# A change to a kernel

A Trainium2 kernel in raw Bass. Each change is traced through the code before it is run; then its result is given, and at the end why.

## The inputs

From the reference program:

~~~python
kernel_name = 'mk_adaln_d1_jaxref_r8_2b9e6b'
~~~

The reference program's inputs, by name, type and shape:

~~~text
L0_attn_x: float32 [16, 512, 128]
L0_attn_ln_g: float32 [128]
L0_attn_ln_b: float32 [128]
L0_attn_Wq: float32 [128, 1024]
L0_attn_Wk: float32 [128, 1024]
L0_attn_Wv: float32 [128, 1024]
L0_attn_Wo: float32 [1024, 128]
L0_ffn_w_gate: float32 [352, 128]
L0_ffn_w_up: float32 [352, 128]
L0_ffn_w_down: float32 [128, 352]
L0_c: float32 [16, 128]
L0_wmod: float32 [128, 768]
~~~

## The kernel

This version passes the check below. Parts that the changes do not touch are left out, as marked.

~~~python
from contextlib import ExitStack
import numpy as np
import concourse.bass as bass
from concourse import mybir
F32 = mybir.dt.float32
I32 = mybir.dt.int32
ALU = mybir.AluOpType
ACT = mybir.ActivationFunctionType
AX_X = mybir.AxisListType.X
P = 128
B = 16
NC = 4
D = 128
H = 16
HP = H // 2
DH = 64
R = 8
# ... lines 18 to 22 left out
SCALE = 0.125
# ... lines 24 to 30 left out
GB_N = 4
G = B // GB_N
T = GB_N * NC
HB = 32
# ... lines 35 to 40 stand in the diff
    eng.sem_inc(passed, 1)
class Chain:
    def __init__(self, eng, sem):
        self.eng, self.sem, self.n, self.base = eng, sem, 0, 0
# ... lines 45 to 48 left out
    def wait(self, n=None):
        self.eng.wait_ge(self.sem, self.base + (self.n if n is None else n))
# ... lines 51 to 53 left out
def make_identity(nc, pool, ident, sem, count, value=1.0):
# ... lines 55 to 58 left out
def bcast(ap, dim, n):
    a = ap.unsqueeze(dim)
    shape = list(a.shape)
    shape[dim] = n
    return a.to_broadcast(shape)
def token_stats(nc, ch, x, raw, mv, done, passed):
    for t in range(NC):
        ch.inc(nc.vector.bn_stats(raw[:, t], x[:, t]))
    wait_apart(ch.eng, ch.sem, ch.base + ch.n, passed)
    for t in range(NC):
        last = nc.vector.bn_aggr(mv[:, t], raw[:, t:t + 1])
    last.then_inc(done, 1)
# ... lines 71 to 74 left out
class HiddenInput:
# ... lines 76 to 79 left out
        at = 0
# ... lines 81 to 95 left out
        at = slice(n * GB_N, (n + 1) * GB_N)
# ... lines 97 to 104 left out
    def vector(self, dve, ch, k, i, passed):
        V, x, md = self.nc.vector, self.x[i], self.md[i]
# ... lines 107 to 118 left out
def front_pass(nc, x, ln_g, ln_b, c, wmod, s_mod, s_c, s_xnt, s_base):
    with ExitStack() as ctx:
        sb = lambda name, shape, dt=F32: ctx.enter_context(nc.sbuf_tensor("f_" + name, shape, dt))
        ps = lambda name, shape: ctx.enter_context(nc.psum_tensor("f_" + name, shape, F32))
        sem = lambda name: ctx.enter_context(nc.semaphore("f_" + name))
        S = 4
# ... lines 125 to 143 left out
        x_in, md_in, saved = ([sem(f"{n}{s}") for s in range(S)] for n in ("x_in", "md_in", "saved"))
        stat_ok, rstd_ok, nm_ok, hat_ok, pool_chain = (
            [sem(f"{n}{k}") for k in range(2)] for n in ("stat_ok", "rstd_ok", "nm_ok", "hat_ok", "pool_chain"))
        nhalf_ok, dve_chain, passed = sem("nhalf_ok"), sem("dve_chain"), sem("passed")
# ... lines 148 to 159 left out
        with nc.Block() as block:
            @block.sync
            def _(sp):
# ... lines 163 to 166 left out
                def store(b, s):
                    sp.wait_ge(evac_ok, b + 1)
                    sp.dma_start(s_xnt[b], xt[s][:]).then_inc(saved[s], 16)
                    sp.dma_start(s_c[b], cm[s][:]).then_inc(saved[s], 16)
                    sp.dma_start(s_base[b], bs[s][:]).then_inc(saved[s], 16)
# ... lines 172 to 193 left out
                for s in range(S):
                    sp.wait_ge(saved[s], STORES * (B // S + 1))
            @block.gpsimd
            def _(pool):
# ... lines 198 to 200 left out
                def rsqrt(b, s, k):
                    wait_apart(pool, stat_ok[k], b + 1, passed)
# ... lines 203 to 213 left out
            def _(act):
# ... lines 215 to 227 left out
                def evacuate(b, s, i):
                    act.wait_ge(saved[s], (b - s) * (STORES // S) + STORES)
# ... lines 230 to 246 left out
            def _(pe):
# ... lines 248 to 273 left out
            def _(dve):
# ... lines 275 to 293 left out
                def make_xn(b, s, product):
                    dve.wait_ge(hat_ok[1], b + 1)
                    scaled = ch.inc(nc.vector.tensor_tensor(ns[s][:], ns[s][:], bcast(lng[:], 1, NC), ALU.mult))
# ... lines 297 to 338 left out
def fp4_blocks(nc, ch, jobs):
    last = {}
    def each(instruction, first=False):
# ... lines 342 to 345 left out
    V = nc.vector
# ... lines 347 to 354 left out
    for k, (v, amax, scale, inv, step, done) in enumerate(jobs):
        ch.wait(last[k])
        V.tensor_tensor(v, v, bcast(scale, 2, QB), ALU.mult).then_inc(done, 1)
# ... lines 358 to 379 left out
def ffn_pass(nc, s_wgu, s_wdn, s_mod, s_x1, s_h, out):
    with ExitStack() as ctx:
        sb = lambda name, shape, dt=F32: ctx.enter_context(nc.sbuf_tensor("m_" + name, shape, dt))
        ps = lambda name, shape: ctx.enter_context(nc.psum_tensor("m_" + name, shape, F32))
        sem = lambda name: ctx.enter_context(nc.semaphore("m_" + name))
# ... lines 385 to 390 left out
        S = 4
# ... lines 392 to 408 left out
        p_y = ps("py", [P, NC, D])
        ident_ok, w_dma, w_turned, w_ok = (sem(n) for n in ("ident_ok", "w_dma", "w_turned", "w_ok"))
        x_in = [sem(f"x_in{s}") for s in range(S)]
        saved = [sem(f"saved{s}") for s in range(2)]
        nhalf_ok, dve_chain, passed = (sem(n) for n in ("nhalf_ok", "dve_chain", "passed"))
# ... lines 414 to 426 left out
        with nc.Block() as block:
            @block.sync
            def _(sp):
# ... lines 430 to 433 left out
                def store(b, s):
                    sp.wait_ge(y_ok, b + 1)
                    sp.dma_start(out[b].rearrange("(c p) d -> p c d", p=P), ys[s % 2][:]).then_inc(saved[s % 2], 16)
# ... lines 437 to 453 left out
                for s in range(2):
                    sp.wait_ge(saved[s], 16 * (B // 2 + 1))
            @block.gpsimd
            def _(pool):
# ... lines 458 to 462 left out
            def _(act):
# ... lines 464 to 472 left out
                def turned(b, s):
                    for k, (at, n) in enumerate(FI_CHUNKS):
                        act.wait_ge(hht_mm, b * NW + (k + 1))
                        nc.scalar.activation(hht[s % 2][0:n, k], p_hht[(NW * s + k) % 2][0:n], ACT.Copy).then_inc(hht_ok, 1)
# ... lines 477 to 491 left out
            def _(pe):
# ... lines 493 to 537 left out
            def _(dve):
                ch = Chain(dve, dve_chain)
                for s in range(2):
                    dve.sem_inc(saved[s], 16)
                def finish(b, s):
                    dve.wait_ge(y_mm, b + 1)
                    dve.wait_ge(saved[s % 2], (b - s % 2) * 8 + 16)
                    ch.link(nc.vector.tensor_tensor(ys[s % 2][:], p_y[:], gb[s][:].to_broadcast([P, NC, D]), ALU.mult))
                    nc.vector.tensor_tensor(ys[s % 2][:], ys[s % 2][:], xs[s][:], ALU.add).then_inc(y_ok, 1)
                def combine(b, s):
                    dve.wait_ge(up_ok, b * NC + NC)
                    nc.vector.tensor_tensor(hh[s % 2][:], sg[s % 2][:], up[s % 2][:], ALU.mult).then_inc(hh_ok, 1)
# ... lines 550 to 575 left out
NQ = T * HP
RING = 8
class Units:
    def __init__(self, eng, banks, filled, emptied, passed):
        self.eng, self.banks, self.filled, self.emptied, self.passed = eng, banks, filled, emptied, passed
        self.n, self.base = 0, 0
    def fill(self, k=1, apart=False):
        at = [self.banks[(self.n + i) % RING] for i in range(k)]
        self.n += k
        if not (isinstance(self.base, int) and self.n <= RING):
            if apart:
                wait_apart(self.eng, self.emptied, self.base + (self.n - RING), self.passed)
            else:
                self.eng.wait_ge(self.emptied, self.base + (self.n - RING))
        return at if k > 1 else at[0]
    def empty(self):
        bank = self.banks[self.n % RING]
# ... lines 593 to 598 stand in the diff
        if apart:
            wait_apart(self.eng, self.emptied, self.base + mark, self.passed)
        else:
            self.eng.wait_ge(self.emptied, self.base + mark)
def attention_pass(nc, Wq, Wk, Wv, Wo, w_gate, w_up, w_down, s_mod, s_c, s_xnt, s_base, s_x1, s_wgu, s_wdn, s_h):
    with ExitStack() as ctx:
        sb = lambda name, shape, dt=F32: ctx.enter_context(nc.sbuf_tensor("a_" + name, shape, dt))
        sem = lambda name: ctx.enter_context(nc.semaphore("a_" + name))
        ident, decay = sb("ident", [P, P]), sb("decay", [P, P])
        wk, wv = sb("wk", [P, H, DH]), sb("wv", [P, H, DH])
        wo = sb("wo", [P, HP, D])
        solve = sb("solve", [P, 2 * NQ * HB + 2 * HB])
        halves = solve[:, HB:HB + 2 * NQ * HB].rearrange("p (z q c) -> p z q c", z=2, c=HB)
        kept, gram = halves[:, 0], halves[:, 1]
# ... lines 613 to 621 stand in the diff
        wkt, wvt, wqt = (blocks[:, i].rearrange("p (h m) -> p h m", m=P) for i in (1, 3, 5))
        recip, root, half = sb("recip", [P, 2, HB]), sb("root", [P, 2, HB]), sb("half", [P, 2, HB])
        outer_all = sb("outer", [P, 4 * KEPT * HB])
        cg = [sb(f"cg{i}", [P, NC, D]) for i in range(2)]
        cc = sb("cc", [P, T, D])
        xa, xb, xc = (sb(n, [P, T, D]) for n in ("xa", "xb", "xc"))
# ... lines 628 to 631 left out
        fp4_tmp = [w_tmp[:, FI * i:FI * i + FI] for i in range(3)]
        fp4_tmp = [w_tmp[:, 3 * FI + NBI * i:3 * FI + NBI * i + NBI] for i in range(3)] + fp4_tmp
# ... lines 634 to 642 stand in the diff
        ident_ok, w_in, consts_ok = sem("ident_ok"), sem("w_in"), sem("consts_ok")
        filled, emptied, units_ok = sem("filled"), sem("emptied"), sem("units_ok")
        cg_in, cg_used = [sem(f"cg_in{i}") for i in range(2)], sem("cg_used")
        cc_in, cc_used = sem("cc_in"), sem("cc_used")
        lead_in, lead_out = sem("lead_in"), sem("lead_out")
# ... lines 648 to 654 stand in the diff
        free, kept_free = (x.rearrange("p q c -> p (q c)") for x in (gram, kept))
        n_x, n_md = GB_N * NC * D, GB_N * 2 * D
# ... lines 657 to 663 left out
        def rows(s, half):
            return slice(s * DH, s * DH + DH) if half is None else slice(s * DH + half * HB, s * DH + half * HB + HB)
        def beside(first, second):
# ... lines 667 to 673 stand in the diff
                self.pe.wait_ge(w_in, 16 * 4)
                for w in (wk, wv, None):
# ... lines 676 to 682 left out
            def gram_stage(self, g):
                def load_and_scale(tp):
                    bb = tp // 2
                    if tp % 2 == 0:
                        self.pe.wait_ge(cg_in[bb % 2], (g * 2 + (bb // 2 + 1)) * 16)
                    for i in range(2):
                        for half in range(2):
                            bank = self.u.fill()
                            last = nc.tensor.matmul(bank[:], cg[bb % 2][:, 2 * (tp % 2) + i], wk[:, 8 * half:8 * half + 8, :].rearrange("p h d -> p (h d)"),
                                                    start=True, stop=True)
                            self.done(last)
# ... lines 694 to 699 stand in the diff
                            for s in range(2):
                                h = 2 * (4 * half + i) + s
                                last = nc.tensor.matmul(bank[rows(s, None), i * P:(i + 1) * P].rearrange("p (t c) -> p t c", t=2), wk[:, h, :],
# ... lines 703 to 718 stand in the diff
            def kept_free(self):
                self.u.need(self.u.mark())
                self.pe.sem_inc(kept_read, 1)
            def to_problems(self, src, mark):
                self.u.need(mark)
                for jb in range(HB // 4):
                    bank = self.u.fill()
# ... lines 726 to 731 stand in the diff
                    bank = self.u.fill()
                    for i in range(4):
# ... lines 734 to 740 stand in the diff
                self.at["lead"] = self.u.mark()
            def scale_rows(self, k, stationary, moving):
# ... lines 743 to 749 left out
                last.then_inc(filled, 2)
                return self.u.mark()
            def squares(self, k, half, mask, known):
# ... lines 753 to 763 left out
                last.then_inc(filled, 4)
                return self.u.mark()
            def schur(self, g):
# ... lines 767 to 772 left out
                for k in range(NQ // 32):
                    if k + 1 < NQ // 32:
# ... lines 775 to 781 stand in the diff
                self.at["sback"] = self.u.mark()
            def assemble(self, g):
# ... lines 784 to 793 left out
            def moments(self, src, mark):
                if mark is not None:
                    self.u.need(mark)
                for tb in range(T // 4):
                    bank = self.u.fill()
                    for i in range(4):
# ... lines 800 to 806 stand in the diff
                    bank = self.u.fill()
                    for i in range(4):
                        for s in range(2):
                            h = 2 * (4 * half + i) + s
# ... lines 811 to 817 stand in the diff
                    two = self.u.fill(2)
                    for b in range(2):
                        for i in range(4):
                            hp = 4 * k + i
                            last = nc.tensor.matmul(two[b][:, i * P:(i + 1) * P].rearrange("p (t r) -> p t r", r=R), w[rows(b, None), hp, :],
# ... lines 823 to 829 stand in the diff
                    two = self.u.fill(2, apart=True)
                    for i in range(8):
                        for c in range(4):
                            for s in range(2):
                                q = 32 * k + 8 * c + i
                                last = nc.tensor.matmul(two[s][32 * c:32 * c + R, i * DH:(i + 1) * DH], src[rows(s, None), q, :],
                                                        pair[rows(s, None), q, :], start=True, stop=True)
# ... lines 837 to 886 stand in the diff
                        bank = self.u.fill()
# ... lines 888 to 894 stand in the diff
                    if c:
                        nc.tensor.matmul(bank[:].rearrange("p (b d) -> p b d", d=D), decay[:],
                                         xb[:].rearrange("p (b c) d -> p b c d", c=NC)[:, :, c - 1],
                                         start=True, stop=False, skip_group_check=True)
                    for bb in range(GB_N):
                        t = NC * bb + c
                        last = nc.tensor.matmul(bank[:, bb * P:(bb + 1) * P], xc[:, t], xa[:, t], start=(c == 0), stop=True,
# ... lines 902 to 920 stand in the diff
                pass
            def move(self, out, view, scale=1.0):
                nc.scalar.activation(out, view, ACT.Copy, scale=scale).then_inc(emptied, 1)
            def flag(self, sem_):
                self.act.wait_ge(emptied, self.u.base + self.u.n)
                self.act.sem_inc(sem_, 1)
# ... lines 927 to 931 left out
            def gram_stage(self, g):
                def ck_units(tp):
                    for i in range(2):
                        for half in range(2):
                            bank = self.u.empty()
                            self.move(ck[tp % 2][:, i, BANK * half:BANK * half + BANK], bank[:])
                def g_units(tp):
                    for half in range(2):
                        bank = self.u.empty()
                        of = lambda x: x.rearrange("p (t h) c -> p h t c", h=HP)[:, 4 * half:4 * half + 4, 2 * tp:2 * tp + 2]
                        columns = bank[:].rearrange("p (h t c) -> p h t c", t=2, c=DH)
# ... lines 943 to 964 stand in the diff
                for s in range(2):
                    bank = self.u.empty()
# ... lines 967 to 972 left out
            def solved(self, dst, scale=1.0):
                self.scale_rows(0)
                for k in range(NQ // 32):
                    if k + 1 < NQ // 32:
                        self.scale_rows(k + 1)
# ... lines 978 to 984 stand in the diff
                self.solved(pair[:].rearrange("p q (z c) -> p q z c", z=2))
            def tiles(self, dst):
# ... lines 987 to 1082 stand in the diff
            def _(sp):
                sp.dma_start(wk[:], Wk.rearrange("k (h d) -> k h d", h=H)).then_inc(w_in, 16)
                sp.dma_start(wv[:], Wv.rearrange("k (h d) -> k h d", h=H)).then_inc(w_in, 16)
                sp.dma_start(xa[:, 0:HP, :], Wq.rearrange("k (h d) -> k h d", h=HP)).then_inc(w_in, 16)
                sp.dma_start(wo[:], Wo.rearrange("(h p) n -> p h n", p=P)).then_inc(w_in, 16)
                def load_c(g, which):
                    for bb in which:
                        sp.wait_ge(cg_used, g * GB_N + bb + 1)
                        sp.dma_start(cg[bb % 2][:], s_c[g * GB_N + bb]).then_inc(cg_in[bb % 2], 16)
                def load_cc(g):
                    sp.wait_ge(cc_used, g + 1)
# ... lines 1094 to 1101 stand in the diff
                        sp.dma_start(base_in[:], s_base[b]).then_inc(base_ok, 16)
# ... lines 1103 to 1114 stand in the diff
                load_c(0, range(2))
                for w, (buf, at, n) in zip((w_gate,) * NW + (w_up,) * NW, ffn_w):
                    sp.dma_start(buf[0:n], w[at:at + n, :]).then_inc(ffn_w_in, 16)
                sp.dma_start(ffn_wd, w_down).then_inc(ffn_w_in, 16)
                load_c(0, range(2, GB_N))
                load_c(1, range(2))
                load_cc(0)
                sp.wait_ge(ffn_w_ok, 1)
# ... lines 1123 to 1138 stand in the diff
                for n in range(G - 1):
                    hidden.store(sp, n, n % 2, n + 1, s_h)
                    if n + 2 < G - 1:
# ... lines 1142 to 1144 left out
                sp.wait_ge(hidden.stored, 16 * (G - 1))
                sp.wait_ge(saved, 16 * B + 16 * GB_N)
                sp.wait_ge(ffn_w_saved, 16 * (2 * NW + 1))
            @block.gpsimd
            def _(pool):
# ... lines 1150 to 1152 left out
                pool.sem_inc(consts_ok, 1)
                nc.gpsimd.memset(nhalf[:], -0.5).then_inc(nhalf_ok, 1)
                pool.wait_ge(nhalf_ok, 1)
                nc.gpsimd.memset(half[:], 0.5).then_inc(nhalf_ok, 1)
                pool.wait_ge(nhalf_ok, 2)
                def roots(n):
                    for i, (a, b) in enumerate(ROOTS):
                        pool.wait_ge(pivots_ok, n * 3 + (i - 2))
                        nc.gpsimd.tensor_tensor(root[:, :, a:b], recip[:, :, a:b], half[:, :, a:b], ALU.pow).then_inc(roots_ok, 1)
                def combine(g):
                    for bb in range(GB_N):
                        b, y = g * GB_N + bb, xc[:, NC * bb:NC * bb + NC]
                        pool.wait_ge(y_out, b + 1)
                        pool.wait_ge(base_ok, b * 32 + 32)
# ... lines 1167 to 1180 stand in the diff
                run(act, Scalar(act))
            @block.tensor
            def _(pe):
                pe.wait_ge(consts_ok, 1)
                run(pe, Tensor(pe))
            @block.vector
            def _(dve):
# ... lines 1188 to 1194 stand in the diff
                def factor(block_, n, done):
                    m = by_columns(block_)
# ... lines 1197 to 1229 left out
                    inverse = pivot(0, settled)
                    for j in range(HB):
                        end = KEPT if j < KEPT else HB
                        ch.wait(inverse)
                        if j + 1 in (ROOTS[0][1], ROOTS[1][1]):
                            dve.sem_inc(pivots_ok, 1)
# ... lines 1236 to 1252 left out
                        if j + 1 < KEPT:
                            inverse = pivot(j + 1, settled)
                            add(j, "left", left)
                            add(j, "right", right)
                        elif j + 1 == KEPT:
                            settled = add(j, "right", right)
                            add(j, "left", left)
                            inverse = pivot(j + 1, settled)
                        elif j + 1 < HB:
                            settled = add(j, "near", near)
                            add(j, "left", left)
                            inverse = pivot(j + 1, settled)
                    ch.wait(inverse)
                    dve.sem_inc(pivots_ok, 1)
# ... lines 1267 to 1270 left out
                    V.tensor_tensor(m[:, :, KEPT:HB, KEPT:HB], m[:, :, KEPT:HB, KEPT:HB], bcast(root[:, :, KEPT:HB], 2, KEPT), ALU.mult).then_inc(done, 1)
                def lead(g):
                    dve.wait_ge(lead_in, g + 1)
                    factor(lead_blocks, g * 2 + 1, lead_out)
                def schur(g):
                    dve.wait_ge(schur_in, g + 1)
                    factor(schur_blocks, g * 2 + 2, schur_out)
                def orthogonalise(g):
                    dve.wait_ge(basis_in, g + 1)
                    for k in range(R):
                        u = basis[:, k]
                        sq = prod[:, 0:2 * DH].rearrange("p (s d) -> p s d", s=2)
                        ch.link(V.tensor_tensor(sq, u, u, ALU.mult))
# ... lines 1284 to 1289 stand in the diff
                            pr = prod[:, 0:n * 2 * DH].rearrange("p (n s d) -> p n s d", s=2, d=DH)
                            ch.link(V.tensor_tensor(wvec[:], u, bcast(dinv[:, :, k], 2, DH), ALU.mult))
                            ch.link(V.tensor_tensor(pr.rearrange("p n s d -> p n (s d)"), rest.rearrange("p n s d -> p n (s d)"),
                                                    bcast(wvec[:].rearrange("p s d -> p (s d)"), 1, n), ALU.mult))
                            ch.link(V.tensor_reduce(dots[:, 0:n], pr, op=ALU.add, axis=AX_X))
                            for s in range(2):
# ... lines 1296 to 1305 stand in the diff
                ch.link(last)
                dve.wait_ge(ident_ok, 2)
# ... lines 1308 to 1321 left out
                dve.sem_inc(ffn_w_ok, 1)
# ... lines 1323 to 1335 left out
def build(nc, x, ln_g, ln_b, Wq, Wk, Wv, Wo, w_gate, w_up, w_down, c, wmod, out):
    scratch = lambda name, shape: nc.dram_tensor(name, shape, F32).ap()
    s_mod = scratch("s_mod", (B, NMOD, D))
    s_c, s_xnt, s_base, s_x1 = (scratch(n, (B, P, NC, D)) for n in ("s_c", "s_xnt", "s_base", "s_x1"))
# ... lines 1340 to 1346 left out
def kernel(**inputs):
# ... lines 1348 to 1351 left out
    for name in _INS:
        a = np.ascontiguousarray(inputs[name])
        arrays[f"in_{name}"] = a
        args.append(nc.dram_tensor(f"in_{name}", a.shape, mybir.dt.from_np(a.dtype), kind="ExternalInput").ap())
# ... lines 1356 to 1359 left out
~~~

## The check

Each version is built for the chip and then run in the instruction-level simulator with its race detector on. The run must end, and the outputs must be finite and agree with the reference within bounds. A version can fail by a data race, a semaphore race, a deadlock, NaN or inf, wrong values, a read of memory that it has not written, or a refusal by the build. The simulator fills memory that was never written with NaN and refuses most reads of bytes that still belong to an earlier tile.

## Change 1, to the kernel above

~~~diff
--- before.py
+++ after.py
@@ -35,6 +35,7 @@
 KEPT = 16
 FACTOR_LINKS = 9 * HB + 6
 ROOTS = ((0, 16), (16, 28), (28, HB))
+LENGTHS = ((0, 6), (6, R))
 BANK = 512
 def wait_apart(eng, sem, count, passed):
     eng.wait_ge(sem, count)
@@ -593,6 +594,8 @@
         self.n += 1
         self.eng.wait_ge(self.filled, self.base + self.n)
         return bank
+    def skip(self, k):
+        self.n += k
     def mark(self):
         return self.n
     def need(self, mark, apart=False):
@@ -613,9 +616,9 @@
         eyes = [solve[:, 0:HB], solve[:, HB + 2 * NQ * HB:2 * HB + 2 * NQ * HB]]
         work, pair = sb("work", [P, NQ, HB]), sb("pair", [P, NQ, DH])
         scaled = sb("scaled", [P, NQ // 2, DH])
-        leads = pair[:, NQ // 2:NQ, :].rearrange("p q (z c) -> p (q z) c", z=2)
+        leads = scaled[:].rearrange("p q (z c) -> p (q z) c", z=2)
         minus = [sb(f"minus{h}", [P, P]) for h in range(2)]
-        ck = [pair[:, 32 * i:32 * i + 32, :].rearrange("p (t h) c -> p t (h c)", t=2) for i in range(2)]
+        ck = [work[:, NQ // 2 * i:NQ // 2 * (i + 1), :].rearrange("p (t h) c -> p t (h c)", t=2) for i in range(2)]
         blocks = sb("blocks", [P, 7, HB * HB])
         by_columns = lambda x: x.rearrange("p b (c r) -> p b c r", r=HB)
         lead_blocks, schur_blocks = blocks[:, 0:3:2], blocks[:, 4:7:2]
@@ -634,9 +637,9 @@
         ya, yb = (sb(n, [P, NQ, R]) for n in ("ya", "yb"))
         basis = sb("basis", [P, R, 2, DH])
         norm, dinv, dots = sb("norm", [P, 2]), sb("dinv", [P, 2, R]), sb("dots", [P, R, 2])
-        wvec = sb("wvec", [P, 2, DH])
+        wvec, length = sb("wvec", [P, 2, DH]), sb("length", [P, 2, R])
         prod = outer_all
-        xnt = [sb(f"xnt{i}", [P, NC, D]) for i in range(2)]
+        xnt = [sb(f"xnt{i}", [P, NC, D]) for i in range(GB_N)]
         base_in, ga = sb("base_in", [P, NC, D]), sb("ga", [P, 1, D])
         nhalf = sb("nhalf", [P, GB_N, NC])
         banks = [ctx.enter_context(nc.psum_tensor(f"a_bank{i}", [P, BANK], F32)) for i in range(RING)]
@@ -648,7 +651,8 @@
         pivots_ok, roots_ok = sem("pivots_ok"), sem("roots_ok")
         schur_in, schur_out = sem("schur_in"), sem("schur_out")
         basis_in, basis_out = sem("basis_in"), sem("basis_out")
-        xnt_in, xnt_used = [sem(f"xnt_in{i}") for i in range(2)], sem("xnt_used")
+        xnt_in, xnt_used = [sem(f"xnt_in{i}") for i in range(GB_N)], sem("xnt_used")
+        norms_ok, lengths_ok = sem("norms_ok"), sem("lengths_ok")
         base_ok, y_out, x1_ok, saved = sem("base_ok"), sem("y_out"), sem("x1_ok"), sem("saved")
         ffn_w_in, ffn_w_ok, ffn_w_saved = sem("ffn_w_in"), sem("ffn_w_ok"), sem("ffn_w_saved")
         pool_chain, dve_chain, passed = sem("pool_chain"), sem("dve_chain"), sem("passed")
@@ -667,7 +671,7 @@
             return bass.AP(first.tensor, first.offset, [first.ap[0], [second.offset - first.offset, 2], first.ap[1]])
         class Tensor:
             def __init__(self, pe):
-                self.pe, self.u, self.at = pe, Units(pe, banks, filled, emptied, passed), {}
+                self.pe, self.u, self.at, self.order = pe, Units(pe, banks, filled, emptied, passed), {}, []
             def done(self, last):
                 last.then_inc(filled, 1)
             def weights(self):
@@ -694,6 +698,8 @@
                     self.at["ck", tp] = self.u.mark()
                 def project(tp):
                     self.u.need(self.at["ck", tp])
+                    if tp % 2 == 1:
+                        self.pe.sem_inc(cg_used, 1)
                     for half in range(2):
                         bank = self.u.fill()
                         for i in range(4):
@@ -703,16 +709,14 @@
                                                         ck[tp % 2][:, :, h * DH:(h + 1) * DH], start=True, stop=True)
                         self.done(last)
                 load_and_scale(0)
+                yield
                 for tp in range(T // 2):
                     if tp + 1 < T // 2:
                         load_and_scale(tp + 1)
-                        if (tp + 1) % 2 == 1:
-                            self.cg_used()
+                        yield
                     project(tp)
+                    yield
                 self.at["gram"] = self.u.mark()
-            def cg_used(self):
-                self.u.need(self.u.mark())
-                self.pe.sem_inc(cg_used, 1)
             def grams_read(self):
                 self.u.need(self.u.mark())
                 self.pe.sem_inc(gram_free, 1)
@@ -726,6 +730,8 @@
                     for i in range(4):
                         last = nc.tensor.transpose(bank[:, i * P:(i + 1) * P], src[:, :, 4 * jb + i], ident[:])
                     self.done(last)
+                    if jb % 2 == 1:
+                        yield
             def from_problems(self, first):
                 rows_ = blocks[:, first:first + 4].rearrange("p b (c r) -> p (b c) r", r=HB)
                 for rb in range(HB // 4):
@@ -734,7 +740,7 @@
                         last = nc.tensor.transpose(bank[:, i * P:(i + 1) * P], rows_[:, :, 4 * rb + i], ident[:])
                     self.done(last)
             def lead_extract(self, g):
-                self.to_problems(leads, self.at["gram"])
+                yield from self.to_problems(leads, self.at["gram"])
             def lead_return(self, g):
                 self.pe.wait_ge(lead_out, g + 1)
                 self.from_problems(0)
@@ -775,7 +781,7 @@
                         marks.append(scale(k + 1))
                     self.u.need(marks[k], apart=True)
                     m = self.squares(k, 1, minus[1], gram)
-                self.to_problems(gram, m)
+                straight(self.to_problems(gram, m))
             def schur_return(self, g):
                 self.pe.wait_ge(schur_out, g + 1)
                 self.from_problems(3)
@@ -800,7 +806,10 @@
                         t = 4 * tb + i
                         last = nc.tensor.matmul(bank[:, i * P:(i + 1) * P], cc[:, t], src(t), start=True, stop=True)
                     self.done(last)
-                return self.u.mark()
+                    mark = self.u.mark()
+                    if tb % 2 == 1:
+                        yield
+                return mark
             def down_to_heads(self, w, src, mark):
                 self.u.need(mark)
                 for half in range(2):
@@ -811,7 +820,9 @@
                             last = nc.tensor.matmul(bank[rows(s, None), i * P:(i + 1) * P].rearrange("p (t r) -> p t r", r=R), w[:, h, :],
                                                     src[:, :, h * R:(h + 1) * R], start=True, stop=True)
                     self.done(last)
-                return self.u.mark()
+                mark = self.u.mark()
+                yield
+                return mark
             def up_to_model(self, w, src, mark):
                 self.u.need(mark)
                 for k in range(2):
@@ -823,7 +834,9 @@
                                                     src[rows(b, None)].rearrange("p (t h) r -> p t h r", h=HP)[:, :, hp, :],
                                                     start=True, stop=True)
                         self.done(last)
-                return self.u.mark()
+                    mark = self.u.mark()
+                    yield
+                return mark
             def apply_inverse(self, src, mark, via):
                 self.u.need(mark, apart=True)
                 def products(k):
@@ -837,50 +850,51 @@
                     last.then_inc(filled, 2)
                     return self.u.mark()
                 marks = [products(0)]
+                yield
                 for k in range(NQ // 32):
                     if k + 1 < NQ // 32:
                         marks.append(products(k + 1))
+                        yield
                     self.u.need(marks[k])
                     for half in range(2):
                         bank = self.u.fill()
                         for i in range(4):
                             last = nc.tensor.transpose(bank[:, i * P:(i + 1) * P], via[:, 8 * (k % 2) + 4 * half + i], ident[:])
                         self.done(last)
-                return self.u.mark()
+                    mark = self.u.mark()
+                    yield
+                return mark
             def subspace(self, g):
                 self.pe.wait_ge(cc_in, (g + 1) * 16 * GB_N)
-                m = self.moments(lambda t: wv[:, :, 0:R], None)
-                m = self.down_to_heads(wk, xa, m)
-                m = self.apply_inverse(ya, m, xb)
-                m = self.up_to_model(wvt, yb, m)
-                m = self.moments(lambda t: xa[:, t], m)
-                m = self.down_to_heads(wk, xb, m)
-                m = self.apply_inverse(ya, m, xa)
+                m = yield from self.moments(lambda t: wv[:, :, 0:R], None)
+                m = yield from self.down_to_heads(wk, xa, m)
+                m = yield from self.apply_inverse(ya, m, xb)
+                m = yield from self.up_to_model(wvt, yb, m)
+                m = yield from self.moments(lambda t: xa[:, t], m)
+                m = yield from self.down_to_heads(wk, xb, m)
+                m = yield from self.apply_inverse(ya, m, xa)
                 self.u.need(m)
-                self.turn(lambda r: yb[:, :, r])
+                yield from self.turn(lambda r: yb[:, :, r])
             def turn(self, src):
                 for rb in range(R // 4):
                     bank = self.u.fill()
                     for i in range(4):
                         last = nc.tensor.transpose(bank[:, i * P:(i + 1) * P], src(4 * rb + i), ident[:])
                     self.done(last)
-                return self.u.mark()
+                mark = self.u.mark()
+                yield
+                return mark
             def output(self, g):
-                self.pe.wait_ge(basis_out, 2 * g + 1)
-                vec = lambda r: basis[:, r].rearrange("p s d -> p (s d)")
-                mu = self.turn(vec)
-                self.u.need(mu)
-                self.pe.sem_inc(basis_used, 1)
-                self.pe.wait_ge(basis_out, 2 * g + 2)
-                mz = self.turn(vec)
-                mp = self.up_to_model(wqt, ya, mu)
-                m = self.apply_inverse(yb, mz, xb)
-                m = self.up_to_model(wkt, ya, m)
-                m = self.moments(lambda t: xa[:, t], m)
+                self.pe.wait_ge(basis_out, g + 1)
+                mz = yield from self.turn(lambda r: basis[:, r].rearrange("p s d -> p (s d)"))
+                mp = yield from self.up_to_model(wqt, yb, mz)
+                m = yield from self.apply_inverse(yb, mz, xb)
+                m = yield from self.up_to_model(wkt, ya, m)
+                m = yield from self.moments(lambda t: xa[:, t], m)
                 self.u.need(m)
                 self.pe.sem_inc(cc_used, 1)
-                m = self.down_to_heads(wv, xb, m)
-                m = self.up_to_model(wo, yb, m)
+                m = yield from self.down_to_heads(wv, xb, m)
+                m = yield from self.up_to_model(wo, yb, m)
                 for buf, mark in ((xc, mp), (xa, m)):
                     self.u.need(mark)
                     for tb in range(T // 4):
@@ -888,7 +902,9 @@
                         for i in range(4):
                             last = nc.tensor.transpose(bank[:, i * P:(i + 1) * P], buf[:, 4 * tb + i], ident[:])
                         self.done(last)
-                m = self.u.mark()
+                        m = self.u.mark()
+                        if tb % 2 == 1:
+                            yield
                 for c in range(NC):
                     self.u.need(m)
                     bank = self.u.fill()
@@ -902,19 +918,20 @@
                                                 skip_group_check=True)
                     self.done(last)
                     m = self.u.mark()
+                    yield
                 self.u.need(m)
                 for bb in range(GB_N):
-                    self.pe.wait_ge(xnt_in[bb % 2], (g * 2 + (bb // 2 + 1)) * 16)
-                    bank = self.u.fill()
+                    self.pe.wait_ge(xnt_in[bb], (g + 1) * 16)
+                    spare = SPARE if bb == GB_N - 1 else 0
+                    bank = self.u.fill(1 + spare)
+                    bank = bank[0] if spare else bank
                     for c in range(NC):
-                        last = nc.tensor.matmul(bank[:, c * P:(c + 1) * P], xnt[bb % 2][:, c], xb[:, NC * bb + c], start=True, stop=True)
-                    self.done(last)
-                    if bb % 2 == 1:
-                        self.u.need(self.u.mark())
-                        self.pe.sem_inc(xnt_used, 2)
+                        last = nc.tensor.matmul(bank[:, c * P:(c + 1) * P], xnt[bb][:, c], xb[:, NC * bb + c], start=True, stop=True)
+                    last.then_inc(filled, 1 + spare)
+                    yield
         class Scalar:
             def __init__(self, act):
-                self.act, self.u = act, Units(act, banks, filled, emptied, passed)
+                self.act, self.u, self.order = act, Units(act, banks, filled, emptied, passed), []
             def grams_read(self):
                 pass
             def kept_free(self):
@@ -943,22 +960,28 @@
                         nc.scalar.activation(of(leads), columns[:, :, :, 0:HB], ACT.Copy)
                         self.move(of(gram), columns[:, :, :, HB:DH])
                 ck_units(0)
+                yield
                 for tp in range(T // 2):
                     if tp + 1 < T // 2:
                         ck_units(tp + 1)
+                        yield
                     g_units(tp)
+                    yield
             def to_problems(self, block_, h, done):
                 for jb in range(HB // 4):
                     bank = self.u.empty()
                     self.move(by_columns(block_)[:, :, 4 * jb:4 * jb + 4, :].rearrange("p s j i -> p j s i"),
                               bank[:].rearrange("p (j s h i) -> p j s h i", j=4, s=2, h=2)[:, :, :, h])
-                self.flag(done)
+                    if jb == HB // 4 - 1:
+                        self.flag(done)
+                    if jb % 2 == 1:
+                        yield
             def from_problems(self, dst):
                 for jb in range(HB // 4):
                     bank = self.u.empty()
                     self.move(dst[:, :, 4 * jb:4 * jb + 4], bank[:].rearrange("p (j q) -> p q j", j=4))
             def lead_extract(self, g):
-                self.to_problems(lead_blocks, 0, lead_in)
+                yield from self.to_problems(lead_blocks, 0, lead_in)
             def lead_return(self, g):
                 self.from_problems(work)
             def scale_rows(self, k):
@@ -978,7 +1001,7 @@
                     self.squares(k, dst, scale)
             def schur(self, g):
                 self.solved(halves.rearrange("p z q c -> p q z c"), -1.0)
-                self.to_problems(schur_blocks, 1, schur_in)
+                straight(self.to_problems(schur_blocks, 1, schur_in))
             def schur_return(self, g):
                 self.from_problems(work)
             def assemble(self, g):
@@ -987,96 +1010,137 @@
                 for tb in range(T // 4):
                     bank = self.u.empty()
                     self.move(dst[:, 4 * tb:4 * tb + 4], bank[:].rearrange("p (t d) -> p t d", d=D))
+                    if tb % 2 == 1:
+                        yield
             def heads(self, dst):
                 for half in range(2):
                     bank = self.u.empty()
                     self.move(dst[:].rearrange("p (t h) r -> p h t r", h=HP)[:, 4 * half:4 * half + 4], bank[:].rearrange("p (h t r) -> p h t r", h=4, r=R))
+                yield
             def model(self, dst, scale=1.0):
                 for k in range(2):
                     for b in range(2):
                         bank = self.u.empty()
                         self.move(dst[:].rearrange("p t (h s r) -> p s h t r", s=2, r=R)[:, b, 4 * k:4 * k + 4],
                                   bank[:].rearrange("p (h t r) -> p h t r", h=4, r=R), scale)
+                    yield
             def inverse(self, dst, via):
                 def products(k):
                     for s in range(2):
                         bank = self.u.empty()
                         self.move(via[:, 8 * (k % 2):8 * (k % 2) + 8, s * DH:(s + 1) * DH], bank[:].rearrange("p (i d) -> p i d", d=DH))
                 products(0)
+                yield
                 for k in range(NQ // 32):
                     if k + 1 < NQ // 32:
                         products(k + 1)
+                        yield
                     for half in range(2):
                         bank = self.u.empty()
                         self.move(dst[:, 32 * k:32 * k + 32].rearrange("p (c i) r -> p i c r", c=4)[:, 4 * half:4 * half + 4],
                                   bank[:].rearrange("p (i c z) -> p i c z", i=4, c=4)[:, :, :, 0:R])
+                    yield
             def turned(self, dst):
                 for rb in range(R // 4):
                     bank = self.u.empty()
                     self.move(dst[:, :, 4 * rb:4 * rb + 4], bank[:].rearrange("p (r q) -> p q r", r=4))
+                yield
             def subspace(self, g):
                 self.act.wait_ge(ffn_w_saved, 16 * (2 * NW + 1))
-                self.tiles(xa)
-                self.heads(ya)
-                self.inverse(yb, xb)
-                self.model(xa)
-                self.tiles(xb)
-                self.heads(ya)
-                self.inverse(yb, xa)
+                yield from self.tiles(xa)
+                yield from self.heads(ya)
+                yield from self.inverse(yb, xb)
+                yield from self.model(xa)
+                yield from self.tiles(xb)
+                yield from self.heads(ya)
+                yield from self.inverse(yb, xa)
                 for rb in range(R // 4):
                     bank = self.u.empty()
                     self.move(basis[:, 4 * rb:4 * rb + 4].rearrange("p r s d -> p r (s d)"), bank[:].rearrange("p (r c) -> p r c", r=4))
                 self.flag(basis_in)
+                yield
             def output(self, g):
-                self.turned(ya)
-                self.turned(yb)
+                yield from self.turned(yb)
                 self.act.wait_ge(saved, g * 16 * GB_N + 16 * GB_N)
-                self.model(xc, SCALE)
-                self.inverse(ya, xb)
-                self.model(xa)
-                self.tiles(xb)
-                self.heads(yb)
-                self.model(xa)
-                self.tiles(xc)
-                self.tiles(xa)
+                yield from self.model(xc, SCALE)
+                yield from self.inverse(ya, xb)
+                yield from self.model(xa)
+                yield from self.tiles(xb)
+                yield from self.heads(yb)
+                yield from self.model(xa)
+                yield from self.tiles(xc)
+                yield from self.tiles(xa)
                 for c in range(NC):
                     bank = self.u.empty()
                     self.move(xb[:].rearrange("p (b c) d -> p b c d", c=NC)[:, :, c], bank[:].rearrange("p (b d) -> p b d", d=D))
+                    yield
                 for bb in range(GB_N):
                     bank = self.u.empty()
                     self.move(xc[:, NC * bb:NC * bb + NC], bank[:].rearrange("p (c d) -> p c d", d=D))
                     self.flag(y_out)
-        basis_used = sem("basis_used")
-        def walk(e, g, last):
-            if not last:
-                e.gram_stage(g + 1)
-                e.lead_extract(g + 1)
+                    self.act.sem_inc(xnt_used, 1)
+                    if bb == GB_N - 1:
+                        self.u.skip(SPARE)
+                        self.act.sem_inc(emptied, SPARE)
+                    yield
+        def straight(steps):
+            for _ in steps:
+                pass
+        orders = {}
+        def woven(e, *parts):
+            done, order = [0] * len(parts), []
+            live = list(range(len(parts)))
+            while live:
+                i = min(live, key=lambda k: (done[k] / parts[k][1], k))
+                at = e.u.n
+                try:
+                    next(parts[i][0])
+                except StopIteration:
+                    live.remove(i)
+                done[i] += e.u.n - at
+                order.append((i, e.u.n))
+            e.order.append(tuple(order))
+            assert orders.setdefault(len(e.order), e.order[-1]) == e.order[-1]
+        def feed(e, g):
+            yield from e.gram_stage(g)
+            yield from e.lead_extract(g)
+        def walk(e, g, ahead):
             e.schur_return(g)
             e.assemble(g)
-            if last:
+            if ahead < 0:
                 e.kept_free()
-            e.subspace(g)
-            if not last:
+            straight(e.subspace(g))
+            if ahead >= 0:
                 e.lead_return(g + 1)
                 e.schur(g + 1)
-            e.output(g)
+            if ahead > 0:
+                woven(e, (e.output(g), OUTPUT_UNITS), (feed(e, g + 2), FEED_UNITS))
+            else:
+                straight(e.output(g))
         def run(eng, e):
             e.weights()
-            e.gram_stage(0)
-            e.lead_extract(0)
+            straight(feed(e, 0))
             e.lead_return(0)
             e.schur(0)
+            straight(feed(e, 1))
             start = e.u.n
-            with eng.Fori(0, G - 1) as g:
+            with eng.Fori(0, G - 2) as g:
                 e.u.base = g * UNITS
-                walk(e, g, False)
+                walk(e, g, 1)
             assert e.u.n - start == UNITS and UNITS % RING == 0
-            e.u.base = (G - 1) * UNITS
+            e.u.base = (G - 2) * UNITS
             e.u.n = start
+            walk(e, G - 2, 0)
             e.grams_read()
-            walk(e, G - 1, True)
-        UNITS = (3 * T + 4 * (HB // 4) + 2 * (NQ // 8) + 16 * (NQ // 32)
-                 + 3 * (T // 4) + 3 * 2 + 4 * 4 + 3 * (R // 4) + 2 * (T // 4) + NC + GB_N)
+            walk(e, G - 1, -1)
+        APPLY_UNITS = 4 * (NQ // 32)
+        FEED_UNITS = 3 * T + HB // 4
+        OUTPUT_UNITS = R // 4 + 3 * 4 + APPLY_UNITS + 3 * (T // 4) + 2 + NC + GB_N
+        SUBSPACE_UNITS = 2 * (T // 4) + 2 * 2 + 2 * APPLY_UNITS + 4 + R // 4
+        SOLVE_UNITS = 2 * (NQ // 32) + NQ // 8 + HB // 4
+        UNITS = FEED_UNITS + OUTPUT_UNITS + SUBSPACE_UNITS + 2 * SOLVE_UNITS + HB // 4
+        SPARE = -UNITS % RING
+        UNITS += SPARE
         LINKS = 2 * FACTOR_LINKS + 4 * R + 6 * (R - 1)
         with nc.Block() as block:
             @block.sync
@@ -1094,8 +1158,6 @@
                     for bb in range(GB_N):
                         sp.dma_start(cc[:, NC * bb:NC * bb + NC], s_c[g * GB_N + bb]).then_inc(cc_in, 16)
                 def tail(g):
-                    for bb in range(2):
-                        load_xnt(g, bb)
                     for bb in range(GB_N):
                         b = g * GB_N + bb
                         sp.wait_ge(x1_ok, b + 1)
@@ -1103,12 +1165,11 @@
                         sp.dma_start(ga[:], s_mod[b, GA:GA + 1, :].partition_broadcast(P)).then_inc(base_ok, 16)
                         if bb >= 1:
                             store(g, bb - 1)
-                        if bb + 2 < GB_N:
-                            load_xnt(g, bb + 2)
                     store(g, GB_N - 1)
-                def load_xnt(g, bb):
-                    sp.wait_ge(xnt_used, g * GB_N + bb + 1)
-                    sp.dma_start(xnt[bb % 2][:], s_xnt[g * GB_N + bb]).then_inc(xnt_in[bb % 2], 16)
+                def load_xnt(g):
+                    for bb in range(GB_N):
+                        sp.wait_ge(xnt_used, g * GB_N + bb + 1)
+                        sp.dma_start(xnt[bb][:], s_xnt[g * GB_N + bb]).then_inc(xnt_in[bb], 16)
                 def store(g, bb):
                     sp.wait_ge(x1_ok, g * GB_N + bb + 2)
                     sp.dma_start(s_x1[g * GB_N + bb], xc[:, NC * bb:NC * bb + NC]).then_inc(saved, 16)
@@ -1123,16 +1184,18 @@
                 for i, (buf, at, n) in enumerate(ffn_w):
                     sp.dma_start(s_wgu[i // NW, at:at + n, :], buf[0:n]).then_inc(ffn_w_saved, 16)
                 sp.dma_start(s_wdn, ffn_wd).then_inc(ffn_w_saved, 16)
+                load_c(1, range(2, GB_N))
                 with sp.Fori(0, G - 2) as g:
-                    load_c(g + 1, range(2, GB_N))
                     load_c(g + 2, range(2))
+                    load_xnt(g)
+                    load_c(g + 2, range(2, GB_N))
+                    load_cc(g + 1)
                     tail(g)
-                    load_cc(g + 1)
-                load_c(G - 1, range(2, GB_N))
+                load_xnt(G - 2)
+                load_cc(G - 1)
                 tail(G - 2)
-                load_cc(G - 1)
+                load_xnt(G - 1)
                 sp.wait_ge(gram_free, 1)
-                sp.wait_ge(saved, 16 * GB_N * G)
                 hidden.load(sp, 0, 0, s_x1, s_mod)
                 sp.wait_ge(kept_read, 1)
                 hidden.load(sp, 1, 1, s_x1, s_mod)
@@ -1167,14 +1230,20 @@
                         nc.gpsimd.tensor_tensor(y, y, ga[:].to_broadcast([P, NC, D]), ALU.mult).then_inc(pool_chain, 1)
                         pool.wait_ge(pool_chain, b + 1)
                         nc.gpsimd.tensor_tensor(y, y, base_in[:], ALU.add).then_inc(x1_ok, 1)
+                def lengths(g):
+                    for i, (a, b) in enumerate(LENGTHS):
+                        pool.wait_ge(norms_ok, g * 2 + (i + 1))
+                        nc.gpsimd.tensor_tensor(length[:, :, a:b], dinv[:, :, a:b], half[:, :, a:b], ALU.pow).then_inc(lengths_ok, 1)
                 roots(1)
+                roots(2)
                 with pool.Fori(0, G - 1) as g:
-                    roots(g * 2 + 2)
                     roots(g * 2 + 3)
+                    lengths(g)
+                    roots(g * 2 + 4)
                     combine(g)
-                roots(2 * G)
                 for n in range(G - 1):
                     hidden.pool(pool, n)
+                lengths(G - 1)
                 combine(G - 1)
             @block.scalar
             def _(act):
@@ -1188,7 +1257,7 @@
                 ch = Chain(dve, dve_chain)
                 V = nc.vector
                 dve.sem_inc(x1_ok, 1)
-                dve.sem_inc(xnt_used, 2)
+                dve.sem_inc(xnt_used, GB_N)
                 dve.sem_inc(saved, 16 * GB_N)
                 dve.sem_inc(cg_used, 2)
                 dve.sem_inc(cc_used, 1)
@@ -1284,6 +1353,8 @@
                         ch.link(V.tensor_reduce(norm[:], sq, op=ALU.add, axis=AX_X))
                         ch.link(V.tensor_scalar(norm[:], norm[:], 1e-30, None, ALU.max))
                         ch.link(V.reciprocal(dinv[:, :, k], norm[:]))
+                        if k + 1 in (LENGTHS[0][1], LENGTHS[1][1]):
+                            dve.sem_inc(norms_ok, 1)
                         n = R - 1 - k
                         if n:
                             rest = basis[:, k + 1:]
@@ -1296,10 +1367,9 @@
                                 ch.inc(V.tensor_tensor(pr[:, :, s], bcast(dots[:, 0:n, s], 2, DH), bcast(u[:, s], 1, n), ALU.mult))
                             ch.wait()
                             ch.link(V.tensor_tensor(rest, rest, pr, ALU.subtract))
-                    dve.sem_inc(basis_out, 1)
-                    dve.wait_ge(basis_used, g + 1)
+                    dve.wait_ge(lengths_ok, g * 2 + 2)
                     for s in range(2):
-                        last = V.tensor_tensor(basis[:, :, s], basis[:, :, s], bcast(dinv[:, s], 2, DH), ALU.mult)
+                        last = V.tensor_tensor(basis[:, :, s], basis[:, :, s], bcast(length[:, s], 2, DH), ALU.mult)
                     last.then_inc(basis_out, 1)
                 for tile in minus:
                     last = V.memset(tile[:], 0.0)
~~~

### Trace

1. Hunks in order.
- `LENGTHS` splits columns 0..6 and 6..8. `Units.skip` is added.
- `leads` moves from `pair` to `scaled`, `ck` from `pair` to `work`.
- `length` is new, and `xnt` grows from 2 to 4 tiles.
- `norms_ok` and `lengths_ok` are new, and `xnt_in` has four.
- `cg_used` is incremented inside `project`. Tensor and Scalar stages become generators.
- `output` uses one normalised basis, so `basis_used` goes.
- `SPARE` units are added; `woven` mixes `output(g)` with `feed(g+2)`.
- Sync and Pool are reordered. `sp.wait_ge(saved, 16 * GB_N * G)` is removed.

2. Shapes. NQ=128, T=16, G=4. `scaled` is [128,64,64], so `leads` is 128×32, as before. `ck[i]` takes 64 rows of 32 from `work`, giving t=2 and 1024 columns, which matches `bank` halves of 512. Legal.

3. Space, in bytes per partition from the printed tensors: ident and decay 1024, wk and wv 8192, wo 4096, solve 33024, work 16384, pair 32768, scaled 16384, minus 1024, blocks 28672, recip/root/half 768, outer 8192, cg 4096, cc 8192, xa/xb/xc 24576, ya/yb 8192, basis 4096, norm/dinv/dots 136, wvec 512, length 64, xnt 8192, base_in 2048, ga 512, nhalf 64. The sum is 211208. The Trainium skill's SBUF page gives 224 less 16 KiB, about 208 KiB, so about 1,600 are left. `w_tmp` and the hidden-input buffers are in unprinted lines, so whether the total is complete is not shown; nothing printed exceeds the limit.

4. Unit counts. Feed: 8·4 + 8·2 + 8 = 56. Output: 2+12+16+12+2+4+4 = 52. Subspace: 8+4+32+4+2 = 50. Solves: 2·32, plus 8. Sum 230, `SPARE` = 2, `UNITS` = 232, divisible by 8. One trip's walk is 8+24+50+8+32+54+56 = 232. The assert holds.

5. Does the spare break the ring? Tensor does `fill(3)` and `then_inc(filled, 3)`. Scalar empties one, `flag` waits for `emptied` to reach `n`, then `skip(2)` and `sem_inc(emptied, 2)`. The increment is ordered behind the activation by that wait, and both counters advance by 3.

6. Do both engines weave alike? Tensor output yields: turn 1, model 2, inverse 8, model 2, moments 2, heads 1, model 2, tiles 4, NC 4, GB 4. Scalar yields the same, with equal units between. Feed yields 1, then 7 loads and 8 projects, then 4, on both sides. The assert on `orders` also compares them. Marks are saved before each yield; `at["gram"]` is taken after one, so it can only be larger and asks for units already filled.

7. Lifetimes in the weave. `output(g)` reads `pair`, which feed no longer writes. `schur(g+1)` last reads `work` and `scaled`; Scalar's first `ck` write waits on a later `filled`, and the tensor-engine page states that matmuls complete in program order. `leads` is transposed by `lead_extract` before `assemble` reuses `scaled`. `gram` is rewritten only after `to_problems(gram, m)`, while `kept` stays until `assemble(g+1)`. No overlap appears.

8. `cg_used`: starts at 2, plus one per odd tp. Feeds 0 and 1 bring it to 10, and `load_c(2, range(2))` needs 9 and 10. `load_c(2, range(2, GB_N))` needs 11 and 12, which tp=1 and tp=3 of feed 2 give. `need(self.at["ck", tp])` precedes each, so the matmuls reading `cg` have ended.

9. Sync against the others. `load_xnt(0)` needs 1..4, initial 4. `load_cc(1)` needs `cc_used` 2, from `output(0)`. `tail(0)` follows, and Scalar in `output(1)` waits `saved` 128, which `tail(0)` supplies. Trip 1: `load_xnt(1)` needs 5..8, given by output 0. `load_xnt(3)` needs 13..16, after output 2. No cycle. `xnt` is reloaded only after Scalar's flag, hence after Tensor's reads.

10. Pool: roots 1, 2; then 3, lengths(0), 4, combine(0); 5, lengths(1), 6. That suits a Vector order of lead(g+1), orthogonalise(g), schur(g+1). The Vector main order is in lines left out; the old Pool order (2g+2, 2g+3) agrees with it. At the end Pool runs `hidden.pool` before `lengths(G - 1)`, so Vector must do hidden work before orthogonalise(3); those lines are not printed.

11. `length`: `norms_ok` rises after `ch.link` of the reciprocal at k=5 and k=7; Pool waits 2g+1 and 2g+2; Vector waits `lengths_ok` 2g+2. `half` is written before. The values are u·dinv^0.5 on both sides instead of u and u·dinv; the product is the same, and 1e-30 bounds the root at 1e15. `basis_out` now rises once per group, and Tensor waits g+1.

12. The removed `saved` wait. It ordered the `s_x1` stores of groups 0..2 before `hidden.load`. Which line does so now? `gram_free` follows `output(2)`, whose Scalar part waited `saved` 192, so groups 0 and 1 have landed for loads 0 and 1. Load 2 reads group 2, stored by `tail(2)`. The printed path to it is `kept_read` and `hidden.store(0)`; neither waits `saved` 256. Scalar's wait for 256 is in `output(3)`, possibly later. The DMA page says two DMAs through one engine are not ordered, and only the completion semaphore counts. The lines just after `if n + 2 < G - 1:` are left out, as is the body of `HiddenInput.load`, so a wait there cannot be excluded or confirmed. A wait on the earlier `hidden.stored` would be one whose strongly ordered increment follows earlier writes of each SDMA engine it uses, as that page states, which lessens the risk.

13. Weighing. Counts, weave, buffers and semaphores close. The riskiest access is the load of `s_x1` group 2 without a printed wait on `saved`; loads 0 and 1 are closed by `self.act.wait_ge(saved, g * 16 * GB_N + 16 * GB_N)` ahead of `gram_free`. No printed line proves a failure, so a pass is the forecast, with a data race as the main alternative, and space or a hang at the tail behind it.

Verdict before the run: it passes the check (chance of passing: 63 in 100).

### Result

The version passed the check. It also gave the right result on a Trainium2 chip.

## Why change 1 passed

A near version failed with a data race:

~~~text
RaceCondition: Single-core race (core 0)
WRITE(a_xb) without proper synchronization with prior op READ(a_xb) which is PE instruction #3300, but this WRITE is only synchronized with PE instructions through #3290.
Prior Instruction I-7260 :  PE Matmult wait:S[a_emptied]>=R[PE_tmp_7257] out=[dt.float32@a_bank0_set:[[512, 128], [1, 128]]] in=[dt.float32@a_ident_set:[[128, 128], [1, 128]], dt.float32@a_xb_set+1024:[[2048, 128], [1, 128]]] start_tensor_calc=True stop_tensor_calc=True is_transpose=True tile_size=(128, 128) tile_position=(0, 0) 
[cut]
~~~

From that version to this one:

~~~diff
--- before.py
+++ after.py
@@ -836,5 +836,5 @@
                         self.done(last)
                     mark = self.u.mark()
-                yield
+                    yield
                 return mark
             def apply_inverse(self, src, mark, via):
@@ -863,5 +863,5 @@
                         self.done(last)
                     mark = self.u.mark()
-                yield
+                    yield
                 return mark
             def subspace(self, g):
@@ -1087,6 +1087,7 @@
             for _ in steps:
                 pass
+        orders = {}
         def woven(e, *parts):
-            done = [0] * len(parts)
+            done, order = [0] * len(parts), []
             live = list(range(len(parts)))
             while live:
@@ -1098,5 +1099,7 @@
                     live.remove(i)
                 done[i] += e.u.n - at
-            e.order.append(tuple(done))
+                order.append((i, e.u.n))
+            e.order.append(tuple(order))
+            assert orders.setdefault(len(e.order), e.order[-1]) == e.order[-1]
         def feed(e, g):
             yield from e.gram_stage(g)
@@ -1113,5 +1116,4 @@
             if ahead > 0:
                 woven(e, (e.output(g), OUTPUT_UNITS), (feed(e, g + 2), FEED_UNITS))
-                assert e.order[-1] == (OUTPUT_UNITS + SPARE, FEED_UNITS)
             else:
                 straight(e.output(g))
~~~

The place most easily broken is the weave of `output(g)` with `feed(e, g + 2)`. Tensor and Scalar each run `woven` alone and name a bank only by their own running `n`, so both must cut the work at the same units. The rule comes from the code: `woven` picks the part by `done[k] / parts[k][1]` after each yield.

Here the `yield` in `up_to_model` and `apply_inverse` stands inside the loop over `k`, as in Scalar's `model` and `inverse`. `assert orders.setdefault(len(e.order), e.order[-1]) == e.order[-1]` compares both sequences at build.

In the near version those yields came after the loop. By hand, both take turn (2 units), the first load (4), then model. Tensor took all 4 model units; Scalar took 2, then a load, since 4/52 exceeds 4/56. So Tensor's units 9 and 10 are model while Scalar reads them as `ck`. The old assert compared only totals, which still agreed.

A wait on a count then no longer covers the intended instruction: the message shows a write of `a_xb` synchronised through PE #3290 while transpose #3300 reads it. The only printed transposes of `xb` are those through `via` in `apply_inverse`; the writer is likely Scalar's move in `inverse`, not named by the message.

The trace in hindsight. The forecast was right. Step 6 decided it: it recounted the yields on both engines (2 per model, 8 per inverse) and cited the `orders` assert, exactly what the near version lacked. The recounts hold: 56 + 52 + 50 + 64 + 8 = 230 units, 232 with `SPARE`, and 211208 printed bytes.

Step 13 ranked the removed `saved` wait above the weave as riskiest; the near run shows the weave was at least as fragile. Steps 3, 10 and 12 rested on left-out lines. The pass settles that the tensors fit, that the Vector and Pool order does not hang, and that the simulator's detector found no race on the third `hidden.load`. Which line orders that load is not printed.

To carry over. When two engines interleave generators separately and match units only by a running count, check that both yield after the same units, not merely that the totals agree.
